# Single product counter for the seven-product up/gate stage, with revised waits around its PSUM copies, row stores and loop split

A Trainium2 kernel in raw Bass, reviewed for correctness before it was run.

## The reference

~~~python
import numpy as np
import jax
import jax.numpy as jnp
def _softmax(x, axis=-1):
    return jax.nn.softmax(x, axis=axis)
def _gelu(x):
    return jax.nn.gelu(x, approximate=True)
def _silu(x):
    return jax.nn.silu(x)
def _sigmoid(x):
    return jax.nn.sigmoid(x)
def _layernorm(x, axis=-1, eps=1e-05):
    m = jnp.mean(x, axis=axis, keepdims=True)
    v = jnp.var(x, axis=axis, keepdims=True)
    return (x - m) / jnp.sqrt(v + eps)
def _scatter_add(tgt, idx, src, axis=0):
    return tgt.at[idx].add(src)
def _segment_sum(src, seg, n):
    return jax.ops.segment_sum(src, seg, n)
kernel_name = 'mk_macaron_d1_jaxref_r4_d84acc'
def setup_inputs(seed: int=0):
    np.random.seed(seed)
    _w = jnp.asarray
    def _L0_attn_setup():
        import jax, jax.numpy as jnp
        import numpy as np
        D_MODEL = 512
        D_STATE = 64
        D_CONV = 4
        HEADDIM = 64
        NHEADS = D_MODEL // HEADDIM
        D_IN_PROJ = 2 * D_MODEL + 2 * D_STATE + NHEADS
        CONV_DIM = D_MODEL + 2 * D_STATE
        B = 2
        L = 256
        def _mamba_fwd(u, W_in, conv_w, conv_b, W_out, A_log, D_param, dt_bias):
            Bb, Ll, _ = u.shape
            proj = u @ W_in.T
            z, x, B_toks, C_toks, dt_toks = jnp.split(proj, [D_MODEL, 2 * D_MODEL, 2 * D_MODEL + D_STATE, 2 * D_MODEL + 2 * D_STATE], axis=-1)
            xBC = jnp.concatenate([x, B_toks, C_toks], axis=-1).transpose(0, 2, 1)
            xBC = jax.lax.conv_general_dilated(xBC, conv_w, window_strides=(1,), padding=[(D_CONV - 1, 0)], feature_group_count=CONV_DIM) + conv_b[None, :, None]
            xBC = jax.nn.silu(xBC.transpose(0, 2, 1))
            x, B_toks, C_toks = jnp.split(xBC, [D_MODEL, D_MODEL + D_STATE], axis=-1)
            A = -jnp.exp(A_log)
            dt = jax.nn.softplus(dt_toks + dt_bias)
            dA = jnp.exp(dt * A)
            xh = x.reshape(Bb, Ll, NHEADS, HEADDIM)
            def step(S, inp):
                dA_t, dt_t, B_t, C_t, x_t = inp
                S = S * dA_t[:, :, None, None] + jnp.einsum('bh,bn,bhp->bhpn', dt_t, B_t, x_t)
                y_t = jnp.einsum('bhpn,bn->bhp', S, C_t)
                return (S, y_t)
            S0 = jnp.zeros((Bb, NHEADS, HEADDIM, D_STATE), u.dtype)
            xs = (dA.transpose(1, 0, 2), dt.transpose(1, 0, 2), B_toks.transpose(1, 0, 2), C_toks.transpose(1, 0, 2), xh.transpose(1, 0, 2, 3))
            _, ys = jax.lax.scan(step, S0, xs)
            y = ys.transpose(1, 0, 2, 3) + D_param[None, None, :, None] * xh
            y = y * jax.nn.silu(z.reshape(Bb, Ll, NHEADS, HEADDIM))
            return y.reshape(Bb, Ll, D_MODEL) @ W_out.T
        key = jax.random.key(seed)
        ks = jax.random.split(key, 8)
        u = jax.random.normal(ks[0], (B, L, D_MODEL), jnp.float32)
        W_in = jax.random.normal(ks[1], (D_IN_PROJ, D_MODEL), jnp.float32) * 0.02
        conv_w = jax.random.normal(ks[2], (CONV_DIM, 1, D_CONV), jnp.float32) * 0.2
        conv_b = jnp.zeros((CONV_DIM,), jnp.float32)
        W_out = jax.random.normal(ks[3], (D_MODEL, D_MODEL), jnp.float32) * 0.02
        A_log = jnp.log(jax.random.uniform(ks[4], (NHEADS,), jnp.float32, 1.0, 16.0))
        D_param = jnp.ones((NHEADS,), jnp.float32)
        dt = jnp.exp(jax.random.uniform(ks[5], (NHEADS,), jnp.float32) * (np.float32(np.log(0.1)) - np.float32(np.log(0.001))) + np.float32(np.log(0.001)))
        dt = jnp.clip(dt, 0.0001)
        dt_bias = dt + jnp.log(-jnp.expm1(-dt))
        return dict(u=u, W_in=W_in, conv_w=conv_w, conv_b=conv_b, W_out=W_out, A_log=A_log, D_param=D_param, dt_bias=dt_bias)
    _L0_attn_in = _L0_attn_setup()
    def _L0_ffn_setup():
        import jax, jax.numpy as jnp
        import numpy as np
        D_MODEL = 512
        D_EXPERT = 2048
        EPS = 1e-08
        def ternary_quant(w):
            scale = jnp.mean(jnp.abs(w)) + EPS
            q = jnp.clip(jnp.round(w / scale), -1.0, 1.0) * scale
            return w + jax.lax.stop_gradient(q - w)
        key = jax.random.key(seed)
        k_x, k_up, k_gate, k_down = jax.random.split(key, 4)
        std_in = 1.0 / np.sqrt(D_MODEL)
        std_exp = 1.0 / np.sqrt(D_EXPERT)
        return {'x': jax.random.normal(k_x, (4, 512, D_MODEL), dtype=jnp.float32), 'W_up': jax.random.normal(k_up, (D_EXPERT, D_MODEL), dtype=jnp.float32) * std_in, 'W_gate': jax.random.normal(k_gate, (D_EXPERT, D_MODEL), dtype=jnp.float32) * std_in, 'W_down': jax.random.normal(k_down, (D_MODEL, D_EXPERT), dtype=jnp.float32) * std_exp}
    _L0_ffn_in = _L0_ffn_setup()
    _d = {'L0_attn_u': _L0_attn_in['u'], 'L0_attn_W_in': _L0_attn_in['W_in'], 'L0_attn_conv_w': _L0_attn_in['conv_w'], 'L0_attn_conv_b': _L0_attn_in['conv_b'], 'L0_attn_W_out': _L0_attn_in['W_out'], 'L0_attn_A_log': _L0_attn_in['A_log'], 'L0_attn_D_param': _L0_attn_in['D_param'], 'L0_attn_dt_bias': _L0_attn_in['dt_bias'], 'L0_ffn_W_up': _L0_ffn_in['W_up'], 'L0_ffn_W_gate': _L0_ffn_in['W_gate'], 'L0_ffn_W_down': _L0_ffn_in['W_down']}
    _x0 = _d['L0_attn_u']
    _d['L0_attn_u'] = jax.random.normal(jax.random.fold_in(jax.random.key(seed), 1), (2, 2048, 512), dtype=_x0.dtype)
    del _x0
    return _d
def reference(L0_attn_u, L0_attn_W_in, L0_attn_conv_w, L0_attn_conv_b, L0_attn_W_out, L0_attn_A_log, L0_attn_D_param, L0_attn_dt_bias, L0_ffn_W_up, L0_ffn_W_gate, L0_ffn_W_down):
    def _L0_attn_ref(u, W_in, conv_w, conv_b, W_out, A_log, D_param, dt_bias):
        import jax, jax.numpy as jnp
        import numpy as np
        D_MODEL = 512
        D_STATE = 64
        D_CONV = 4
        HEADDIM = 64
        NHEADS = D_MODEL // HEADDIM
        D_IN_PROJ = 2 * D_MODEL + 2 * D_STATE + NHEADS
        CONV_DIM = D_MODEL + 2 * D_STATE
        B = 2
        L = 256
        def _mamba_fwd(u, W_in, conv_w, conv_b, W_out, A_log, D_param, dt_bias):
            Bb, Ll, _ = u.shape
            proj = u @ W_in.T
            z, x, B_toks, C_toks, dt_toks = jnp.split(proj, [D_MODEL, 2 * D_MODEL, 2 * D_MODEL + D_STATE, 2 * D_MODEL + 2 * D_STATE], axis=-1)
            xBC = jnp.concatenate([x, B_toks, C_toks], axis=-1).transpose(0, 2, 1)
            xBC = jax.lax.conv_general_dilated(xBC, conv_w, window_strides=(1,), padding=[(D_CONV - 1, 0)], feature_group_count=CONV_DIM) + conv_b[None, :, None]
            xBC = jax.nn.silu(xBC.transpose(0, 2, 1))
            x, B_toks, C_toks = jnp.split(xBC, [D_MODEL, D_MODEL + D_STATE], axis=-1)
            A = -jnp.exp(A_log)
            dt = jax.nn.softplus(dt_toks + dt_bias)
            dA = jnp.exp(dt * A)
            xh = x.reshape(Bb, Ll, NHEADS, HEADDIM)
            def step(S, inp):
                dA_t, dt_t, B_t, C_t, x_t = inp
                S = S * dA_t[:, :, None, None] + jnp.einsum('bh,bn,bhp->bhpn', dt_t, B_t, x_t)
                y_t = jnp.einsum('bhpn,bn->bhp', S, C_t)
                return (S, y_t)
            S0 = jnp.zeros((Bb, NHEADS, HEADDIM, D_STATE), u.dtype)
            xs = (dA.transpose(1, 0, 2), dt.transpose(1, 0, 2), B_toks.transpose(1, 0, 2), C_toks.transpose(1, 0, 2), xh.transpose(1, 0, 2, 3))
            _, ys = jax.lax.scan(step, S0, xs)
            y = ys.transpose(1, 0, 2, 3) + D_param[None, None, :, None] * xh
            y = y * jax.nn.silu(z.reshape(Bb, Ll, NHEADS, HEADDIM))
            return y.reshape(Bb, Ll, D_MODEL) @ W_out.T
        return _mamba_fwd(u, W_in, conv_w, conv_b, W_out, A_log, D_param, dt_bias)
    def _L0_ffn_ref(x, W_up, W_gate, W_down):
        import jax, jax.numpy as jnp
        import numpy as np
        D_MODEL = 512
        D_EXPERT = 2048
        EPS = 1e-08
        def ternary_quant(w):
            scale = jnp.mean(jnp.abs(w)) + EPS
            q = jnp.clip(jnp.round(w / scale), -1.0, 1.0) * scale
            return w + jax.lax.stop_gradient(q - w)
        wu = ternary_quant(W_up)
        wg = ternary_quant(W_gate)
        wd = ternary_quant(W_down)
        up = jnp.einsum('bsd,ed->bse', x, wu)
        gate = jnp.einsum('bsd,ed->bse', x, wg)
        hidden = jax.nn.silu(up) * gate
        return jnp.einsum('bse,de->bsd', hidden, wd)
    x = L0_attn_u
    x = x + 0.5 * _L0_ffn_ref(_layernorm(x, axis=-1), L0_ffn_W_up, L0_ffn_W_gate, L0_ffn_W_down)
    x = x + _L0_attn_ref(_layernorm(x, axis=-1), L0_attn_W_in, L0_attn_conv_w, L0_attn_conv_b, L0_attn_W_out, L0_attn_A_log, L0_attn_D_param, L0_attn_dt_bias)
    x = x + 0.5 * _L0_ffn_ref(_layernorm(x, axis=-1), L0_ffn_W_up, L0_ffn_W_gate, L0_ffn_W_down)
    return x
_drawn_inputs = setup_inputs
def setup_inputs(seed=0):
    import zlib
    import numpy as np
    out = dict(_drawn_inputs(seed))
    spreads = {'L0_attn_conv_b': (0.0, 0.8), 'L0_attn_D_param': (1.0, 0.6)}
    factors = {'L0_attn_W_in': 3.683,
     'L0_attn_conv_w': 3.815,
     'L0_attn_W_out': 3.333,
     'L0_attn_A_log': 8.0,
     'L0_attn_dt_bias': 8.0}
    for name, (base, spread) in spreads.items():
        noise = np.random.default_rng([zlib.crc32(name.encode()), seed]).standard_normal(out[name].shape)
        drawn = base * np.exp(spread * noise) if base else spread * noise
        out[name] = jnp.asarray(drawn.astype(out[name].dtype))
    for name, factor in factors.items():
        out[name] = (out[name] * factor).astype(out[name].dtype)
    return out
~~~

## The kernel before

This version failed with a data race:

~~~text
RaceCondition: Single-core race (core 0)
WRITE(f1_gate_ps0) without proper synchronization with prior op READ(f1_gate_ps0) which is Activation instruction #103, but this WRITE is only synchronized with Activation instructions through #102.
Prior Instruction I-771 : ACT Activation wait:S[f1_p3_done]>=2 out=[dt.float32@f1_h_set+512:[[2048, 128], [1, 512]]] in=[dt.float32@f1_gate_ps0_set:[[512, 128], [1, 512]], 0, dt.float32@silu_scale_set:[[1, 128], [1, 1]], 0] func=ActivationFunctionType.Silu  update:S[f1_sil_done]++1
Current Instruction I-773 : ACT Activation wait:S[f1_p1_done]>=3 out=[dt.float32@f1_gate_ps0_set:[[512, 128], [1, 512]]] in=[dt.float32@f1_up_ps1_set:[[512, 128], [1, 512]], 0, 1, 0] func=ActivationFunctionType.Copy  update:S[f1_u1_done]++1
~~~

Parts that the change does not touch are left out, as marked.

~~~python
from contextlib import ExitStack
import concourse.bass as bass
from concourse import mybir
F32 = mybir.dt.float32
F16 = mybir.dt.float16
F8 = mybir.dt.float8e4
ALU = mybir.AluOpType
ACT = mybir.ActivationFunctionType
AX = mybir.AxisListType
P = 128
B, L, D, E = 2, 2048, 512, 2048
H, N, HD = 8, 64, 64
KD, KE = D // P, E // P
TG = 512
CH = TG // P
NG = B * L // TG
GB = NG // B
NCONV = (D + 2 * N) // P
TAPS = 4
DTW = 32
W_IN = 2 * D + 2 * N + H
LN_EPS, Q_EPS = 1e-5, 1e-8
XS = 2.0 ** 9
HS = 2.0 ** -5
HT, HE, HK = TG // 2, D // 2, KE // 2
AS = 2.0 ** 7
A_MIN = -200.0
def macaron_kernel(nc, u, w_up, w_gate, w_down, w_in, w_out, conv_w, conv_b, head_par, out):
    top = ExitStack()
    def sb(ctx, name, shape, dt=F32):
        return ctx.enter_context(nc.sbuf_tensor(name, shape, dt))
    def ps(ctx, name, shape, dt=F32):
        return ctx.enter_context(nc.psum_tensor(name, shape, dt))
    def sem(ctx, name):
        return ctx.enter_context(nc.semaphore(name))
    def sems(ctx, name, n):
        return [sem(ctx, f"{name}{i}") for i in range(n)]
    with top:
# ... lines 39 to 73 left out
        N_LATE = len(late_loads)
# ... lines 75 to 83 left out
        def ffn_part(tag, first):
            ctx = ExitStack()
            with ctx:
# ... lines 87 to 98 left out
                NC = 2 if first else 1
                A_ps, B_ps, C_ps, E_ps, G_ps = up_ps, gate_ps[0], gate_ps[1], tr_ps[0], tr_ps[1]
                rows = [[late[:, 3584 * b + 1792 * i:3584 * b + 1792 * (i + 1)].bitcast(F16)
                         .rearrange("p (c o d) -> p c o d", c=2, o=7) for i in range(2)] for b in range(2)]
# ... lines 103 to 113 left out
                turned = sem(ctx, tag + "turned")
                ug_done = sem(ctx, tag + "ug_done")
                sil_done = sem(ctx, tag + "sil_done")
                hid_done = sems(ctx, tag + "hid_done", 2)
                sum_step = sem(ctx, tag + "sum_step")
                hhi_done = sem(ctx, tag + "hhi_done")
                hla_done = sems(ctx, tag + "hla_done", 2)
                hlo_done = sems(ctx, tag + "hlo_done", 2)
                down_done = sem(ctx, tag + "down_done")
                res_done = sem(ctx, tag + "res_done")
                sp_free = sem(ctx, tag + "sp_free")
                pe_free = sem(ctx, tag + "pe_free")
                x_in = sem(ctx, tag + "x_in")
                x_out = rows_out if first else sem(ctx, tag + "x_out")
                p1_done, p2_done, p3_done, p4_done, p5_done, p6_done, p7_done = (sem(ctx, f"{tag}p{i}_done") for i in range(1, 8))
                u1_done = sem(ctx, tag + "u1_done")
                u2_done = sem(ctx, tag + "u2_done")
                u4_done = sem(ctx, tag + "u4_done")
                c22_done = sem(ctx, tag + "c22_done")
                c5_done = sem(ctx, tag + "c5_done")
                ln_step = sem(ctx, tag + "ln_step")
                rh_done = sem(ctx, tag + "rh_done")
                rl_done = sem(ctx, tag + "rl_done")
                st_turned = sem(ctx, tag + "st_turned")
# ... lines 138 to 177 left out
                TERNARY = ([(0, q, n, n + 256) for q in (0, 2) for n in (0, 256)]
# ... lines 179 to 182 left out
                N_TERN, T_EARLY, T_AFTER = len(TERNARY), 8, (1, 1, 1, 1, 1, 1, 1, 1, 2, 1, 2, 1, 2, 1, 1, 0)
                AT_DOWN = [n for n, piece in enumerate(TERNARY) if piece[0] == 2]
# ... lines 185 to 190 left out
                PRODUCT = dict(P1=(0, 1, ((0, 0), (0, 1), (1, 0), (1, 1))), P2=(1, 0, ((0, 0),)), P3=(2, 6, ((0, 1),)),
                               P4=(3, 2, ((1, 0),)), P5=(4, 3, ((0, 1), (1, 1))), P6=(5, 4, ((0, 1), (1, 0), (1, 1))),
                               P7=(6, 5, ((1, 0), (1, 1))))
                ORDER = ("P2", "P1", "P3", "P5", "P7", "P6", "P4")
                T_ORDER = ("P5", "P7", "P6", "P4")
                STEPS = [sum(len(PRODUCT[name][2]) for name in ORDER[:j + 1]) for j in range(7)]
                def down_at(g, name):
                    return after(7 * g + 1 + ORDER.index(name))
                def res_at(g, k):
                    return after(STEPS[-1] * g + k)
                BANK = (0, 1, 2, 0, 1, 0, 1)
                def bank(name):
                    n = BANK[ORDER.index(name)]
                    return up_ps[0][:, :] if n == 2 else down_ps[:, D * n:D * (n + 1)]
                def at_first(p):
                    return 3 if p < HK - 1 else 2
                def pair_of(g, p):
                    return HK * (g - NC) + p
                def sums_of(g, p):
                    return sums[p % 2 if g >= NC else 0]
                def sum_parts(g, p):
                    A12, A11, A22, A21 = (h[:, p % 2, k, :] for k in range(4))
                    return A11, A12, A21, A22, [sums_of(g, p)[:, k, :] for k in range(4)]
                def pair_sums_start(eng, ops, g, p):
                    A11, A12, A21, A22, (S1, S2, S3, S4) = sum_parts(g, p)
                    for half in range(2):
                        eng.wait_ge(hid_done[half], after(HK * g + p + 1))
                    if g >= NC:
                        eng.wait_ge(hlo_done[p % 2], after(HK // 2 * g + p // 2))
                        if p == 0:
# ... lines 221 to 239 left out
                with nc.Block() as block:
                    @block.sync
                    def _(sp):
                        start_counts(sp, [turned], done_before)
                        def turn(g):
                            sp.wait_ge(xnh_done, after(CH * g + CH))
                            sp.wait_ge(xnl_done, after(CH * g + CH))
                            sp.wait_ge(ug_done, after(KE * g))
                            sp.sem_inc(sp_free, 1)
                            for dst, src in zip(xtp, (xnh, xnl)):
                                sp.dma_start_transpose(dst.rearrange("p (n t) -> p n t", t=P),
                                                       src.rearrange("p c d -> p (c d)")).then_inc(turned, 16)
                        def turn_sums(g):
                            sp.wait_ge(rh_done, after(2 * (g - NC) + 2))
                            sp.wait_ge(rl_done, after(2 * (g - NC) + 2))
                            if g > NC:
                                sp.wait_ge(p4_done, after(pair_of(g, 0)))
                            sp.sem_inc(sp_free, 1)
                            for dst, src in zip(xst, rows[g % 2]):
                                sp.dma_start_transpose(dst.rearrange("p (n t) -> p n t", t=P),
                                                       src.rearrange("p c o d -> p (c o d)")).then_inc(st_turned, 16)
                        def load(g, src, at):
                            sp.dma_start(xa[:, slot(g), :, :], src[:, CH * at:CH * at + CH, :]).then_inc(x_in, 16)
                        def store(g):
                            sp.wait_ge(res_done, res_at(g, STEPS[-1]))
                            sp.dma_start(out_v[:, CH * g:CH * g + CH, :], xa[:, slot(g), :, :]).then_inc(x_out, 16)
                        if first:
                            load(0, u_v, 0)
# ... lines 268 to 270 left out
                                        sp.wait_ge(tr_done, after(KD))
                                    sp.dma_start(raw_q(w, q), raws[w][0][:, q * 2048:(q + 1) * 2048])\
                                      .then_inc(raw_in[4 * w + q], 16)
                            sp.wait_ge(x_in, 16)
                            load(1, u_v, 1)
                            turn(1)
                            sp.wait_ge(tern_done, N_TERN)
                            load(2, u_v, 2)
                        else:
                            sp.wait_ge(rows_out, 16 * NG)
                            sp.wait_ge(chunks_out, 16 * CH * 5)
                            load(2, out_v, 2)
                            sp.wait_ge(chunks_out, 16 * CH * NG)
                            load(1, out_v, 1)
                        for g in range(NG):
                            if NC <= g + 1 < NG:
                                turn_sums(g + 1)
                            if first and g + 1 == NG - 1:
                                sp.wait_ge(st_turned, 32 * (NG - NC))
                                sp.wait_ge(t_done, 4)
                                for dst, src in late_loads:
                                    sp.dma_start(dst, src[:, :]).then_inc(late_in, 16)
                            store(g)
                            if g + 3 < NG + first:
                                sp.wait_ge(x_out, 16 * (g + 1))
                                load(g + 3, *((u_v, g + 3) if first and g + 3 < NG else (out_v, (g + 3) % NG)))
                        if not first:
                            sp.wait_ge(x_out, 16 * NG)
                    @block.gpsimd
                    def _(pool):
                        start_counts(pool, [rstd_done, *hla_done, *hlo_done] + [sum_step] * first, done_before)
                        if first:
                            nc.gpsimd.memset(ones[:, :], 1.0).then_inc(const_done, 1)
                            nc.gpsimd.memset(neg_half[:, :], -0.5).then_inc(const_done, 1)
# ... lines 305 to 320 left out
                        def t_sums():
                            B11, B21, B22, T4, T1, T2, T3 = (wd[:, i, :, :] for i in range(7))
                            pool.wait_ge(tern_done, N_TERN)
                            for dst, a, b in ((T1, b12, B11), (T3, B22, b12), (T2, B22, T1), (T4, B21, T2)):
                                if dst is T4 or dst is T2:
                                    pool.wait_ge(t_done, 3 if dst is T4 else 1)
                                nc.gpsimd.tensor_tensor(dst, a, b, ALU.subtract, saturate=False).then_inc(t_done, 1)
                        def s_sum(i):
                            for n in range(2):
# ... lines 330 to 334 left out
                                dst, a, b, op = ((S1, A21, A22, ALU.add), (S3, A11, A21, ALU.subtract),
                                                 (S2, S1, A11, ALU.subtract), (S4, A12, S2, ALU.subtract))[i]
                                nc.gpsimd.tensor_tensor(dst, a, b, op, saturate=False).then_inc(s_done, 1)
                        def group(g, more_ln, between=None):
                            for p in range(HK):
# ... lines 340 to 355 left out
                            if first and g == 1:
                                s_sum(2)
                                s_sum(3)
                        def seven(g, ln):
                            for p in range(HK):
                                low_parts(g, p, 0, sums[p % 2])
# ... lines 362 to 373 left out
                    def _(act):
# ... lines 375 to 397 left out
                        def rows_high(g, c):
                            n = 2 * (g - NC) + c
                            if g - 2 >= NC:
                                act.wait_ge(st_turned, 32 * (g - 1 - NC))
                            if first and g < NC + 2 and c == 0:
                                act.wait_ge(t_done, 4)
# ... lines 404 to 408 left out
                        def silu(g, i):
                            if first and i < 2 and g == 0:
                                act.wait_ge(up_done, i + 1)
                            else:
                                act.wait_ge(ug_done, after(KE * g + i + 1))
                            act.wait_ge(hlo_done[i // 2 % 2], after(HK // 2 * g + i // 4))
                            nc.scalar.activation(halves(i, i // 2 % 2), two(up_ps[i % 2][:, :]), ACT.Silu,
                                                 scale=silu_scale[:, 0:1]).then_inc(sil_done, 1)
                        if first:
                            for w in range(2):
# ... lines 419 to 439 left out
                        def group(g, between=None):
                            for i in range(KE):
                                if between is None or i:
                                    silu(g, i)
                                if between is not None:
                                    between(i)
                                if i and i % 2 == 0:
                                    hid_high(g, i // 2 - 1)
                                    sums_high(g, i // 2 - 1)
                                if g == NC - 1 and i in (10, 13):
                                    rows_high(g + 1, (i - 10) // 3)
                            hid_high(g, HK - 1)
                            sums_high(g, HK - 1)
                            if between is not None:
                                high_rows(g + 1, 0, CH)
                            else:
                                for c in range(2):
                                    rows_high(g + 2, c)
                        def up_first(g, p):
                            act.wait_ge(p2_done, after(pair_of(g, p) + 1))
                            act.wait_ge(hlo_done[p % 2], after(HK // 2 * g + p // 2))
                            nc.scalar.activation(h[:, p % 2, 0:2, :], two(A_ps[p % 2][:, :]), ACT.Silu,
                                                 scale=silu_scale[:, 0:1]).then_inc(sil_done, 1)
                        def up_second(g, p):
                            act.wait_ge(p3_done, after(pair_of(g, p) + 1))
                            nc.scalar.activation(h[:, p % 2, 2:4, :], two(B_ps[:, :]), ACT.Silu,
                                                 scale=silu_scale[:, 0:1]).then_inc(sil_done, 1)
                        def copy_p1(g, p):
                            act.wait_ge(p1_done, after(pair_of(g, p) + 1))
                            if p == 0:
                                act.wait_ge(hid_done[0], after(HK * g))
                            nc.scalar.activation(B_ps[:, :], A_ps[p % 2][:, :], ACT.Copy).then_inc(u1_done, 1)
                        def copy_u2(g, p):
                            act.wait_ge(p6_done, after(pair_of(g, p) + 1))
                            for half in range(2 if p == 0 else 1):
                                act.wait_ge(hid_done[half], after(HK * g + p))
                            nc.scalar.activation(C_ps[:, :], B_ps[:, :], ACT.Copy).then_inc(u2_done, 1)
                        def copy_p5(g, p):
                            act.wait_ge(p5_done, after(pair_of(g, p) + 1))
                            act.wait_ge(c22_done, after(pair_of(g, p)))
                            nc.scalar.activation(p5_sb, E_ps[:, :], ACT.Copy).then_inc(c5_done, 1)
                        def seven(g):
                            copy_p1(g, 0)
                            copy_p5(g, 0)
                            for p in range(HK):
                                up_first(g, p)
                                copy_u2(g, p)
                                if p:
# ... lines 488 to 494 left out
                            sums_high(g, HK - 1)
                            if g + 2 < NG:
                                for c in range(2):
                                    rows_high(g + 2, c)
                            if first and g == NG - 1:
                                for k in range(KD):
                                    copy_transposed(k)
                        if first:
# ... lines 503 to 505 left out
                            group(0, w_down_sums)
                        group(NC - 1)
                        for g in range(NC, NG):
                            seven(g)
                    @block.vector
                    def _(dve):
# ... lines 512 to 572 left out
                        def rows_low(g, c):
                            dve.wait_ge(rh_done, after(2 * (g - NC) + c + 1))
                            hi, lo = (rows[g % 2][i][:, c, :, :] for i in range(2))
                            for to, src, of in ((lo[:, 0:2, :], two(tr_ps[0][:, :]), hi[:, 0:2, :]),
# ... lines 577 to 584 left out
                        def hidden(g, i):
                            dve.wait_ge(sil_done, after(KE * g + i + 1))
                            if first and i < 2 and g == 0:
                                dve.wait_ge(ug_done, after(i + 1))
                            at = halves(i, i // 2 % 2)
                            nc.vector.scalar_tensor_tensor(at, at, hid_scale[:, 0:1], two(gate_ps[i % 2][:, :]),
                                                           ALU.mult, ALU.mult).then_inc(hid_done[i % 2], 1)
                        def add_product(g, name):
                            j = ORDER.index(name)
                            dve.wait_ge(down_done, down_at(g, name))
                            for n, (row, column) in enumerate(PRODUCT[name][2]):
                                if n == 0 and j:
# ... lines 597 to 607 left out
                        def group(g, between=None):
                            for i in range(KE):
# ... lines 610 to 612 left out
                                if between is not None:
# ... lines 614 to 617 left out
                                    if i == 8:
                                        dve.wait_ge(stat_done, after(CH * (g + 1) + CH))
                                        dve.wait_ge(sil_done, after(KE * g + i + 1))
                                        variance(g + 1)
                                    continue
# ... lines 623 to 640 left out
                            for name in ORDER:
                                add_product(g, name)
                                if name in ("P1", "P3"):
                                    c = 0 if name == "P1" else 2
                                    normalize_rows(g + 1, c, c + 2)
                                    low_rows(g + 1, c, c + 2)
                        def up_sum(g, p):
                            n = pair_of(g, p)
                            dve.wait_ge(u2_done, after(n + 1))
                            dve.wait_ge(c5_done, after(n + 1))
                            nc.vector.tensor_tensor(B_ps[:, :], B_ps[:, :], p5_sb, ALU.add).then_inc(u4_done, 1)
                        def gate_sum(g, p):
                            dve.wait_ge(p7_done, after(pair_of(g, p) + 1))
                            nc.vector.tensor_tensor(G_ps[:, :], C_ps[:, :], p5_sb, ALU.add).then_inc(c22_done, 1)
                        def hidden_second(g, p):
                            dve.wait_ge(sil_done, after(KE * g + 2 * p + 2))
                            dve.wait_ge(c22_done, after(pair_of(g, p) + 1))
                            at = h[:, p % 2, 2:4, :]
                            nc.vector.scalar_tensor_tensor(at, at, hid_scale[:, 0:1], two(G_ps[:, :]), ALU.mult, ALU.mult)\
                              .then_inc(hid_done[1], 1)
                        def hidden_first(g, p):
                            dve.wait_ge(p4_done, after(pair_of(g, p) + 1))
                            dve.wait_ge(sil_done, after(KE * g + 2 * p + 1))
                            at = h[:, p % 2, 0:2, :]
                            nc.vector.scalar_tensor_tensor(at, at, hid_scale[:, 0:1], two(C_ps[:, :]), ALU.mult, ALU.mult)\
                              .then_inc(hid_done[0], 1)
                        def seven(g):
                            ln = g + 2 if g + 2 < NG else NG if first and g == NG - 1 else None
                            for p in range(HK):
                                if p:
                                    pair_sums(dve, nc.vector, g, p - 1)
# ... lines 672 to 679 left out
                                hidden_first(g, p)
                                if ln == NG and p == HK - 1:
                                    normalize(NG, 0, CH, lambda c: xn[:, c, :], xn_done)
                            pair_sums(dve, nc.vector, g, HK - 1)
                            add_products(g, ln if ln != NG else None)
                        if first:
                            dve.wait_ge(x_in, 16)
# ... lines 687 to 703 left out
                        def ternary(n):
# ... lines 705 to 717 left out
                            nc.vector.scalar_tensor_tensor(dst, src, half[:, w:w + 1], m, ALU.is_gt, ALU.subtract,
                                                           saturate=False)\
                              .then_inc(tern_done, 1)
                        def last_weights(e):
# ... lines 722 to 729 left out
                        if first:
# ... lines 731 to 737 left out
                                if n == 4:
                                    weight_scale(1)
                                ternary(n)
                            group(0, last_weights)
                        group(NC - 1)
                        for g in range(NC, NG):
                            seven(g)
                    @block.tensor
                    def _(pe):
                        start_counts(pe, [ug_done, down_done, p1_done, p2_done, p3_done, p4_done, p5_done, p6_done, p7_done]
                                     + ([tr_done] if first else []), done_before)
                        def transposes(n, k):
                            if k == 0:
                                pe.wait_ge(xn_done, after(n + 1))
                                if n:
                                    pe.wait_ge(xnl_done, after(2 * CH))
                                    pe.wait_ge(c5_done, after(pair_of(NG, 0)))
                                    pe.wait_ge(hid_done[1], after(HK * NG))
                            pe.wait_ge(xlo_done[k % 2], after(2 * n + k // 2))
                            for c in range(CH):
# ... lines 758 to 760 left out
                        def up_gate(g, i):
# ... lines 762 to 765 left out
                            up_or_gate(i, 0)
                            up_or_gate(i, 1).then_inc(ug_done, 1)
                        def up_or_gate(i, which):
                            e, w, acc = block_of(i), (wu, wg)[which], (up_ps, gate_ps)[which][i % 2]
# ... lines 770 to 778 left out
                        def product(g, name, m, p0=0, p1=HK):
                            weight, kind, _ = PRODUCT[name]
                            j = ORDER.index(name)
                            if m == 0 and p0 == 0:
                                if BANK[j] == 2:
                                    pe.wait_ge(sil_done, after(KE * (g + 1) - 1))
                                else:
                                    before = [k for k in range(j) if BANK[k] == BANK[j]]
# ... lines 787 to 794 left out
                            if first and m == 0 and p0 == 0:
                                pe.wait_ge(tern_done, N_TERN)
                                if name in T_ORDER:
                                    pe.wait_ge(t_done, 1 + T_ORDER.index(name))
                            at = bank(name)[:, m * HE:(m + 1) * HE]
                            for p in range(p0, p1):
# ... lines 801 to 804 left out
                            if m == 1:
                                last.then_inc(down_done, 1)
                        def down(g, filled, leave):
                            product(g, "P2", 0, filled, HK - 1)
                            product(g, "P1", 0, filled, HK - 1)
                            product(g, "P3", 0, 0, HK - 1)
                            if leave:
                                transposes(1, 0)
# ... lines 813 to 822 left out
                        def group(g, between=None):
                            for i in range(KE):
                                if between is None or i > 3:
                                    up_gate(g, i)
                                if between is not None:
                                    between(i)
                            down(g, 0, False)
                        SEVEN = dict(P1=(wu[:, 0:2, :], 0), P2=(wu[:, 2:4, :], 1), P3=(ws[:, 3, :, :], 4), P4=(wg[:, 2:4, :], 6),
                                     P5=(ws[:, 0, :, :], 2), P6=(ws[:, 1, :, :], 5), P7=(ws[:, 2, :, :], 3))
                        def of_pair(p, name, acc, fresh):
                            w, o = SEVEN[name]
                            pe.sem_inc(pe_free, 1)
                            for j, e in enumerate((p + HK, p)):
                                for k in range(2):
                                    for part in range(2):
                                        last = nc.tensor.matmul(acc[:, j * HT:(j + 1) * HT], w[:, k, e * P:(e + 1) * P],
                                                                xop[part][:, o, k, :, :],
                                                                start=(fresh and (j, k, part) == (0, 0, 0)),
                                                                stop=(k, part) == (1, 1), skip_group_check=True)
                            return last
                        def p1(g, p):
                            n = pair_of(g, p)
                            if p == 0:
                                pe.wait_ge(st_turned, 32 * (g - NC + 1))
                                pe.wait_ge(res_done, res_at(g - 1, STEPS[ORDER.index("P3")]))
                            pe.wait_ge(sil_done, after(KE * g + 2 * p - 3 if p > 1 else KE * g))
                            of_pair(p, "P1", A_ps[p % 2], True).then_inc(p1_done, 1)
                        def p2(g, p):
                            pe.wait_ge(u1_done, after(pair_of(g, p) + 1))
                            of_pair(p, "P2", A_ps[p % 2], False).then_inc(p2_done, 1)
                        def p5(g, p, rows_too):
                            if p == 0 and rows_too:
                                pe.wait_ge(rl_done, after(2 * (g - NC) + 4))
                            pe.wait_ge(c5_done, after(pair_of(g, p)))
                            of_pair(p, "P5", E_ps, True).then_inc(p5_done, 1)
                        def p6(g, p):
                            pe.wait_ge(u1_done, after(pair_of(g, p) + 1))
                            of_pair(p, "P6", B_ps, False).then_inc(p6_done, 1)
                        def p7(g, p):
                            pe.wait_ge(u2_done, after(pair_of(g, p) + 1))
                            of_pair(p, "P7", C_ps, False).then_inc(p7_done, 1)
                        def p3(g, p):
                            pe.wait_ge(u4_done, after(pair_of(g, p) + 1))
                            of_pair(p, "P3", B_ps, False).then_inc(p3_done, 1)
                        def p4(g, p):
                            pe.wait_ge(c22_done, after(pair_of(g, p) + 1))
                            of_pair(p, "P4", C_ps, False).then_inc(p4_done, 1)
                        def seven(g, rows_too, leave):
                            FILL = 4
                            if first:
                                pe.wait_ge(s_done, 8)
                            p1(g, 0)
                            p5(g, 0, rows_too)
                            p2(g, 0)
                            for p in range(HK):
                                p6(g, p)
                                if p < HK - 1:
                                    p1(g, p + 1)
                                else:
                                    product(g, "P2", 0, 0, FILL)
                                p7(g, p)
                                if p == HK - 1:
                                    product(g, "P1", 0, 0, FILL)
                                p3(g, p)
                                if p < HK - 1:
# ... lines 888 to 894 left out
                        if first:
                            def weight_sum(w):
# ... lines 897 to 899 left out
                                nc.tensor.matmul(down_ps[:, 2 * HE * (w % 2):2 * HE * (w % 2) + 4], ones[:, :], wsum[:, w, :],
                                                 start=True, stop=True).then_inc(sum_done, 1)
                            def last_sum(i):
                                if i == 1:
# ... lines 904 to 907 left out
                                    for k in range(2):
                                        pe.wait_ge(sil_done, after(k + 1))
                                        up_or_gate(k + 2, 0)
                                        if k == 0:
                                            weight_sum(1)
                                    for k in range(2):
                                        up_or_gate(k, 1).then_inc(ug_done, 1)
                                if i in (2, 3):
                                    pe.wait_ge(hid_done[i % 2], after(1))
                                    up_or_gate(i, 1).then_inc(ug_done, 1)
                                if i == 5:
                                    weight_sum(2)
                            for k in range(KD):
                                transposes(0, k)
                            weight_sum(0)
                            group(0, last_sum)
                        group(NC - 1)
                        with pe.Fori(NC, NG - 2) as g:
                            seven(g, True, False)
                        seven(NG - 2, False, False)
                        seven(NG - 1, False, first)
        def ssm_part():
            ctx = ExitStack()
            with ctx:
                xpad = sb(ctx, "s_xpad", [P, TAPS - 1 + TG])
                hist = sb(ctx, "s_hist", [P, B, NCONV, TAPS - 1])
                xc = sb(ctx, "s_xc", [P, B, NCONV, TG])
                cc = sb(ctx, "s_cc", [P, B, TG])
                zs = sb(ctx, "s_zs", [P, B, KD, TG])
# ... lines 937 to 1024 left out
                N_SET = 8
                W_TR, W_BC, W_DTA, W_ALL = (0, 1, 2, 3), 4, 5, 16
                CONV = (4, 0, 1, 2, 3)
                FIRST, LAST, BEHIND = (0, 0), (GB - 1, 1), (GB, 0)
# ... lines 1029 to 1036 left out
                SP_STEPS, SP_HALF = 17, 9
# ... lines 1038 to 1060 left out
                def all_groups(eng, group):
                    with eng.Fori(0, GB - 1) as j:
                        for b in range(B):
                            group((j, b), follower((j, b)), (j + 1, b))
                    group((GB - 1, 0), LAST, None)
                    group(LAST, None, BEHIND)
                with nc.Block() as block:
                    @block.sync
                    def _(sp):
# ... lines 1070 to 1075 left out
                            sp.wait_ge(xn_done, after(order(f)))
                            sp.dma_start(xa[:, 2, :, :], out_v[:, bass.ds(tile(f, 0), CH), :]).then_inc(x_in, 16)
                        def load_chunk(f, c):
                            sp.dma_start(xa[:, 0, c, :], out_v[:, bass.ds(tile(f, c), 1), :]).then_inc(r_in, 16)
                        def store_chunk(g, c):
                            q = CH * order(g) + c
                            sp.wait_ge(res_done, after(q + 1))
                            sp.dma_start(out_v[:, bass.ds(tile(g, c), 1), :], xa[:, 0, c, :]).then_inc(chunks_out, 16)
                        start_counts(sp, [], done_before)
                        sp.wait_ge(rows_out, 16 * (NG - 1))
                        load((0, 1))
                        for c in range(CH):
                            load_chunk(FIRST, c)
                        sp.wait_ge(rows_out, 16 * NG)
                        move_c(FIRST)
                        def group(g, front, ahead):
                            if ahead is not None:
                                load(ahead)
                            if front is not None:
                                move_c(front)
                            for c in range(CH):
                                store_chunk(g, c)
                                if front is not None:
                                    sp.wait_ge(chunks_out, 16 * (CH * order(g) + c + 1))
                                    load_chunk(front, c)
                        all_groups(sp, group)
                        sp.wait_ge(cc_in, 32 * NG)
                    @block.gpsimd
                    def _(pool):
# ... lines 1105 to 1639 left out
def kernel(L0_attn_u, L0_attn_W_in, L0_attn_conv_w, L0_attn_conv_b, L0_attn_W_out, L0_attn_A_log, L0_attn_D_param,
# ... lines 1641 to 1650 left out
    arrays = dict(
# ... lines 1652 to 1659 left out
        head_par=np.ascontiguousarray(np.tile(np.concatenate(
# ... lines 1661 to 1663 left out
    args = [nc.dram_tensor("in_" + n, a.shape, mybir.dt.from_np(a.dtype), kind="ExternalInput").ap()
            for n, a in arrays.items()]
    res = nc.dram_tensor("res", (B * L, D), F32, kind="ExternalOutput").ap()
# ... lines 1667 to 1670 left out
~~~

## The change

The feed-forward stage computes up and gate together as seven block products per pair of expert chunks. The change replaces seven completion semaphores with one, `p_done`, whose threshold `product_at` derives from the order in which the tensor engine issues the products. It orders the ScalarE copy of P1 into `B_ps` after the previous SiLU has read that bank. Row stores now complete one at a time, so later waits on them can go, and group `NG - 2` joins the tensor-engine loop with its row wait.

~~~diff
--- before.py
+++ after.py
@@ -124,9 +124,9 @@
                 sp_free = sem(ctx, tag + "sp_free")
                 pe_free = sem(ctx, tag + "pe_free")
                 x_in = sem(ctx, tag + "x_in")
                 x_out = rows_out if first else sem(ctx, tag + "x_out")
-                p1_done, p2_done, p3_done, p4_done, p5_done, p6_done, p7_done = (sem(ctx, f"{tag}p{i}_done") for i in range(1, 8))
+                p_done = sem(ctx, tag + "p_done")
                 u1_done = sem(ctx, tag + "u1_done")
                 u2_done = sem(ctx, tag + "u2_done")
                 u4_done = sem(ctx, tag + "u4_done")
                 c22_done = sem(ctx, tag + "c22_done")
@@ -205,8 +205,15 @@
                 def at_first(p):
                     return 3 if p < HK - 1 else 2
                 def pair_of(g, p):
                     return HK * (g - NC) + p
+                def product_at(g, name, p):
+                    turn_of = ("P6", "P1", "P7", "P3", "P5", "P4", "P2")
+                    if name in ("P1", "P5", "P2"):
+                        n = 3 + 7 * (p - 1) + turn_of.index(name) if p else ("P1", "P5", "P2").index(name)
+                    else:
+                        n = 3 + 7 * p + (turn_of if p < HK - 1 else ("P6", "P7", "P3", "P4")).index(name)
+                    return after(7 * HK * (g - NC) + n + 1)
                 def sums_of(g, p):
                     return sums[p % 2 if g >= NC else 0]
                 def sum_parts(g, p):
                     A12, A11, A22, A21 = (h[:, p % 2, k, :] for k in range(4))
@@ -252,9 +259,9 @@
                         def turn_sums(g):
                             sp.wait_ge(rh_done, after(2 * (g - NC) + 2))
                             sp.wait_ge(rl_done, after(2 * (g - NC) + 2))
                             if g > NC:
-                                sp.wait_ge(p4_done, after(pair_of(g, 0)))
+                                sp.wait_ge(p_done, product_at(g - 1, "P4", HK - 1))
                             sp.sem_inc(sp_free, 1)
                             for dst, src in zip(xst, rows[g % 2]):
                                 sp.dma_start_transpose(dst.rearrange("p (n t) -> p n t", t=P),
                                                        src.rearrange("p c o d -> p (c o d)")).then_inc(st_turned, 16)
@@ -276,10 +283,8 @@
                             turn(1)
                             sp.wait_ge(tern_done, N_TERN)
                             load(2, u_v, 2)
                         else:
-                            sp.wait_ge(rows_out, 16 * NG)
-                            sp.wait_ge(chunks_out, 16 * CH * 5)
                             load(2, out_v, 2)
                             sp.wait_ge(chunks_out, 16 * CH * NG)
                             load(1, out_v, 1)
                         for g in range(NG):
@@ -290,10 +295,11 @@
                                 sp.wait_ge(t_done, 4)
                                 for dst, src in late_loads:
                                     sp.dma_start(dst, src[:, :]).then_inc(late_in, 16)
                             store(g)
+                            if g < NG - 1:
+                                sp.wait_ge(x_out, 16 * (g + 1))
                             if g + 3 < NG + first:
-                                sp.wait_ge(x_out, 16 * (g + 1))
                                 load(g + 3, *((u_v, g + 3) if first and g + 3 < NG else (out_v, (g + 3) % NG)))
                         if not first:
                             sp.wait_ge(x_out, 16 * NG)
                     @block.gpsimd
@@ -455,28 +461,29 @@
                             else:
                                 for c in range(2):
                                     rows_high(g + 2, c)
                         def up_first(g, p):
-                            act.wait_ge(p2_done, after(pair_of(g, p) + 1))
+                            act.wait_ge(p_done, product_at(g, "P2", p))
                             act.wait_ge(hlo_done[p % 2], after(HK // 2 * g + p // 2))
                             nc.scalar.activation(h[:, p % 2, 0:2, :], two(A_ps[p % 2][:, :]), ACT.Silu,
                                                  scale=silu_scale[:, 0:1]).then_inc(sil_done, 1)
                         def up_second(g, p):
-                            act.wait_ge(p3_done, after(pair_of(g, p) + 1))
+                            act.wait_ge(p_done, product_at(g, "P3", p))
                             nc.scalar.activation(h[:, p % 2, 2:4, :], two(B_ps[:, :]), ACT.Silu,
                                                  scale=silu_scale[:, 0:1]).then_inc(sil_done, 1)
                         def copy_p1(g, p):
-                            act.wait_ge(p1_done, after(pair_of(g, p) + 1))
+                            act.wait_ge(p_done, product_at(g, "P1", p))
                             if p == 0:
                                 act.wait_ge(hid_done[0], after(HK * g))
+                            act.wait_ge(sil_done, after(KE * g + 2 * p))
                             nc.scalar.activation(B_ps[:, :], A_ps[p % 2][:, :], ACT.Copy).then_inc(u1_done, 1)
                         def copy_u2(g, p):
-                            act.wait_ge(p6_done, after(pair_of(g, p) + 1))
+                            act.wait_ge(p_done, product_at(g, "P6", p))
                             for half in range(2 if p == 0 else 1):
                                 act.wait_ge(hid_done[half], after(HK * g + p))
                             nc.scalar.activation(C_ps[:, :], B_ps[:, :], ACT.Copy).then_inc(u2_done, 1)
                         def copy_p5(g, p):
-                            act.wait_ge(p5_done, after(pair_of(g, p) + 1))
+                            act.wait_ge(p_done, product_at(g, "P5", p))
                             act.wait_ge(c22_done, after(pair_of(g, p)))
                             nc.scalar.activation(p5_sb, E_ps[:, :], ACT.Copy).then_inc(c5_done, 1)
                         def seven(g):
                             copy_p1(g, 0)
@@ -649,18 +656,18 @@
                             dve.wait_ge(u2_done, after(n + 1))
                             dve.wait_ge(c5_done, after(n + 1))
                             nc.vector.tensor_tensor(B_ps[:, :], B_ps[:, :], p5_sb, ALU.add).then_inc(u4_done, 1)
                         def gate_sum(g, p):
-                            dve.wait_ge(p7_done, after(pair_of(g, p) + 1))
+                            dve.wait_ge(p_done, product_at(g, "P7", p))
                             nc.vector.tensor_tensor(G_ps[:, :], C_ps[:, :], p5_sb, ALU.add).then_inc(c22_done, 1)
                         def hidden_second(g, p):
                             dve.wait_ge(sil_done, after(KE * g + 2 * p + 2))
                             dve.wait_ge(c22_done, after(pair_of(g, p) + 1))
                             at = h[:, p % 2, 2:4, :]
                             nc.vector.scalar_tensor_tensor(at, at, hid_scale[:, 0:1], two(G_ps[:, :]), ALU.mult, ALU.mult)\
                               .then_inc(hid_done[1], 1)
                         def hidden_first(g, p):
-                            dve.wait_ge(p4_done, after(pair_of(g, p) + 1))
+                            dve.wait_ge(p_done, product_at(g, "P4", p))
                             dve.wait_ge(sil_done, after(KE * g + 2 * p + 1))
                             at = h[:, p % 2, 0:2, :]
                             nc.vector.scalar_tensor_tensor(at, at, hid_scale[:, 0:1], two(C_ps[:, :]), ALU.mult, ALU.mult)\
                               .then_inc(hid_done[0], 1)
@@ -743,9 +750,9 @@
                         for g in range(NC, NG):
                             seven(g)
                     @block.tensor
                     def _(pe):
-                        start_counts(pe, [ug_done, down_done, p1_done, p2_done, p3_done, p4_done, p5_done, p6_done, p7_done]
+                        start_counts(pe, [ug_done, down_done, p_done]
                                      + ([tr_done] if first else []), done_before)
                         def transposes(n, k):
                             if k == 0:
                                 pe.wait_ge(xn_done, after(n + 1))
@@ -845,29 +852,29 @@
                             if p == 0:
                                 pe.wait_ge(st_turned, 32 * (g - NC + 1))
                                 pe.wait_ge(res_done, res_at(g - 1, STEPS[ORDER.index("P3")]))
                             pe.wait_ge(sil_done, after(KE * g + 2 * p - 3 if p > 1 else KE * g))
-                            of_pair(p, "P1", A_ps[p % 2], True).then_inc(p1_done, 1)
+                            of_pair(p, "P1", A_ps[p % 2], True).then_inc(p_done, 1)
                         def p2(g, p):
                             pe.wait_ge(u1_done, after(pair_of(g, p) + 1))
-                            of_pair(p, "P2", A_ps[p % 2], False).then_inc(p2_done, 1)
+                            of_pair(p, "P2", A_ps[p % 2], False).then_inc(p_done, 1)
                         def p5(g, p, rows_too):
                             if p == 0 and rows_too:
                                 pe.wait_ge(rl_done, after(2 * (g - NC) + 4))
                             pe.wait_ge(c5_done, after(pair_of(g, p)))
-                            of_pair(p, "P5", E_ps, True).then_inc(p5_done, 1)
+                            of_pair(p, "P5", E_ps, True).then_inc(p_done, 1)
                         def p6(g, p):
                             pe.wait_ge(u1_done, after(pair_of(g, p) + 1))
-                            of_pair(p, "P6", B_ps, False).then_inc(p6_done, 1)
+                            of_pair(p, "P6", B_ps, False).then_inc(p_done, 1)
                         def p7(g, p):
                             pe.wait_ge(u2_done, after(pair_of(g, p) + 1))
-                            of_pair(p, "P7", C_ps, False).then_inc(p7_done, 1)
+                            of_pair(p, "P7", C_ps, False).then_inc(p_done, 1)
                         def p3(g, p):
                             pe.wait_ge(u4_done, after(pair_of(g, p) + 1))
-                            of_pair(p, "P3", B_ps, False).then_inc(p3_done, 1)
+                            of_pair(p, "P3", B_ps, False).then_inc(p_done, 1)
                         def p4(g, p):
                             pe.wait_ge(c22_done, after(pair_of(g, p) + 1))
-                            of_pair(p, "P4", C_ps, False).then_inc(p4_done, 1)
+                            of_pair(p, "P4", C_ps, False).then_inc(p_done, 1)
                         def seven(g, rows_too, leave):
                             FILL = 4
                             if first:
                                 pe.wait_ge(s_done, 8)
@@ -921,11 +928,10 @@
                                 transposes(0, k)
                             weight_sum(0)
                             group(0, last_sum)
                         group(NC - 1)
-                        with pe.Fori(NC, NG - 2) as g:
+                        with pe.Fori(NC, NG - 1) as g:
                             seven(g, True, False)
-                        seven(NG - 2, False, False)
                         seven(NG - 1, False, first)
         def ssm_part():
             ctx = ExitStack()
             with ctx:
@@ -1081,9 +1087,8 @@
                             q = CH * order(g) + c
                             sp.wait_ge(res_done, after(q + 1))
                             sp.dma_start(out_v[:, bass.ds(tile(g, c), 1), :], xa[:, 0, c, :]).then_inc(chunks_out, 16)
                         start_counts(sp, [], done_before)
-                        sp.wait_ge(rows_out, 16 * (NG - 1))
                         load((0, 1))
                         for c in range(CH):
                             load_chunk(FIRST, c)
                         sp.wait_ge(rows_out, 16 * NG)
~~~

## The check

The check is the build for the chip, then a run in the instruction-level simulator with its race detector on. The run must end, and the outputs must be finite and agree with the reference within bounds. The ways it can end:

A. it passes
B. a data race: two accesses to the same memory (SBUF, PSUM or DRAM) that nothing orders, a PSUM bank conflict among them
C. a semaphore race: a wait that different increments can meet, or an increment or clear that is not ordered with a wait and can change what the wait sees
D. deadlock or hang: instructions wait on each other for ever, whether the build finds the cycle, the simulator stops, or the run times out
E. NaN or inf turns up in an output or on the way
F. wrong values: finite, but they differ from the reference by more than the check allows
G. a read of memory that was never written or still holds another tile's data, or an access out of bounds
H. the build refuses the kernel: no space, an operand or instruction that the hardware rules do not allow, or a check of the builder such as low-precision accumulation
I. the chip stops the program with an error

## The review, before the run

**Reported race.** ACT runs `up_second(g, p)`, which reads `B_ps`, then `copy_p1(g, p+1)`, which overwrites it.
- `up_first(p)` brings `sil_done` to 2p+1 and `up_second(p)` to 2p+2, above KE·g.
- `copy_p1(g, p)` now has `act.wait_ge(sil_done, after(KE * g + 2 * p))`, which is exactly `up_second(p-1)`.
- At p=0 it is the last SiLU of the previous group (2·HK = KE).
- The increment comes earlier on ACT itself, so no cycle forms.

**`product_at` against PE order.** The prologue is P1, P5, P2 (0–2). A trip with p<7 issues P6(p), P1(p+1), P7(p), P3(p), P5(p+1), P4(p), P2(p+1). The last trip issues P6, P7, P3, P4.
- The total is 3+7·7+4 = 56 = 7·HK, so the group base `7 * HK * (g - NC)` is right.
- P1 of p+1 gets 3+7p+1, which matches.
- P4 of pair 7 gets 55, a wait of 56. `turn_sums(g)` therefore waits for every product of group g-1, as before.
- `p_done` has one producer in program order, and `start_counts` gives it one starting increment like the others.
- The tail of the PE trip (P5, P4, P2) is not shown. The order fits the dependencies: P4 needs `c22_done` and P2 needs the next `u1_done`, so P5 is the natural filler.

**Other PSUM banks.**
- A: `p1(p)` waits for sil 2p-3, which is `up_first(p-2)`. At p=0 it also waits for the P3 residual, which shares `up_ps[0]`. Safe.
- B: copy, P6 (`u1_done`), `copy_u2` read, `up_sum` (`u2_done`), P3 (`u4_done`), SiLU. Closed.
- C: `copy_u2(p)` waits for `hid_done[0]` of `hidden_first(p-1)`. P7 waits for u2, P4 for c22. Safe.
- E: P5 waits for `c5_done`. At p=0 `rows_low` must have left `tr_ps[0]`.
- G: `gate_sum(p)` follows `hidden_second(p-1)` through P7 → `copy_u2` → `hid_done[0]`, provided the hidden DVE lines put `hidden_second` before `hidden_first`.
- `p5_sb`: `copy_p5` waits for the previous `c22_done`. Safe.

**Loop split.** For g=NG-2, `p5` now waits for `rl_done` at 2(NG-2-NC)+4 = 2(NG-NC). Those rows are produced at the end of DVE `seven(NG-3)`, before PE needs them, and the total equals the wait. The old split left this read of `tr_ps[0]` without an explicit wait. Group NG-1 has no later rows, so False is right there.

**Written bits.** P1 and P5 start fresh. B and C accumulate onto ACT data with `start=False`. The Trainium skill's PSUM page says engine writes leave the bits alone; earlier `group()` gate matmuls set them on both banks and nothing clears them afterwards. Safe.

**SP waits.** In the first part, `if g < NG - 1` carries SP to `rows_out` 112 = 16·7, with one store in flight at a time.
- The SSM part's removed wait was the same number. Its early loads need groups 0 and 4 in DRAM and slot 0, apparently released by store 6; all are covered.
- `rows_out` 128 is still waited on in the SSM part, so the second part may drop it.
- The SSM chunk loop waits up to 16·28 before its last group, which covers the removed 16·20. The last four stores are met by the full 16·32.

**Algebra.** U2=P1+P6 goes to C. B+P5+P3 is the second up half, C+P7+P5 the second gate half, and C+P7+P4 the first, with T4 = B21−T2 giving the plus sign. The weight sums stay within ±4, exact in fp8.

**Least trust.** The remaining pairs and groups of `seven`: the earlier run stopped at the first pair. The hidden waits on the two `sums` buffers, the hidden PE tail and any leftover `p1_done`–`p7_done` name cannot be confirmed. If it fails, another unordered access there is likeliest.

A 0.60, B 0.16, C 0.06, D 0.05, E 0.02, F 0.05, G 0.02, H 0.03, I 0.01

Forecast: A.

## The result

The version passed the check. It also gave the right result on a Trainium2 chip.

## Why

The earlier run names the pair of accesses. The prior read, I-771, writes `f1_h_set+512` and waits `f1_p3_done` >= 2. A row of `h` is 2·4·256 = 2048 elements, so offset 512 is `h[:, 0, 2:4, :]`, which is `up_second` of an even pair. The current write, I-773, reads `f1_up_ps1`, which is `A_ps[1]`, so it is `copy_p1` of an odd pair. Thresholds 2 and 3 fit pairs 0 and 1 of group `NC` with one starting increment.

Both instructions run on ACT, in that code order, and both touch `B_ps` (`gate_ps[0]`). The detector did not accept engine order alone: the write was ordered only through Activation #102, and the read was #103.

**The added order.** `act.wait_ge(sil_done, after(KE * g + 2 * p))` in `copy_p1` closes this. `up_second(g, p-1)` is SiLU number `KE * g + 2 * p`. A wait one lower would have been met by `up_first(g, p-1)`, and the same read would have stayed unordered. The wait cannot block ACT for ever, because the message itself places the read before the write in code order.

**One counter for seven products.** `product_at` counts three products in the prologue, seven in each trip with `p < HK - 1`, and four in the last trip. That is 3 + 7·7 + 4 = 56 = 7·HK, the group stride it uses. All increments come from PE. The Trainium skill's tensor-engine page says matmuls complete in program order, so a count names a product.

- Using the seven-entry order for the last trip would give P4 the threshold 58 against a total of 56.
- In code order DVE's `hidden_first(g, HK-1)` comes before the residual adds of group g, and PE's `p1(g+1, 0)` is the first product that would raise the count.
- `hidden_first` would wait for products that PE cannot issue before `res_done` rises, so the kernel would hang. This is worked out, not run.

**PSUM accumulation onto copied data.** P6 and P7 run with `start=False` onto data that ACT wrote. The Trainium skill's PSUM page says such writes do not change the written bits. The earlier `group` trips wrote both gate banks with matmuls, and later fresh products go to `A_ps`, `E_ps`, `down_ps` and `up_ps`. The values came out right in the simulator and on the chip.

**Loop split.** `pe.Fori(NC, NG - 1)` now gives group `NG - 2` the wait `rl_done` >= 2(NG−2−NC)+4 = 2(NG−NC). That is the full number of row pieces, the last two of them made in the DVE and ACT work of group `NG - 3`. Extending the loop to `NG` would ask for two more than exist and hang; not run.

**Row stores.** SP now passes `x_out` 16·(g+1) for every g below `NG - 1`, so in the first part it has met 112 before the state-space part begins. The removed `rows_out` wait was that same number. Before the change, the first part waited only for g up to 5, so stores 6 and 7 could both be counting on one semaphore when 112 was tested. The earlier run did not get as far as a report on this.

**Not settled.** The tail of the PE trip, most of DVE's `seven`, and the `sums` waits are left out. The pass is consistent with a trip order that agrees with `product_at`, but does not show the lines. Several edits were made together, so only the `sil_done` wait is tied to a reported fault. Whether each of the others was needed was not run.

## On a chip

A simulator pass leaves open how the real engines overlap. Here a right result on a Trainium2 chip is reported. It does not by itself show that every ordering holds at other timings.

## The review in hindsight

The forecast was right. The deciding step was the count for the reported bank: `up_second(p)` brings `sil_done` to 2p+2, so the wait in `copy_p1` lands "exactly" on `up_second(p-1)`. The second was the walk through `product_at`, which reached 56 per group and matched the shorter last trip.

There is one unsupported step in the algebra. "T4 = B21−T2 giving the plus sign" matches a line of `t_sums`, whose operands, apart from `b12`, are views of `wd`. Those serve the down products in `PRODUCT`. The P4 of `seven` takes `wg[:, 2:4, :]` and entry 6 of `xop`, and the lines that form that operand are left out. The sign there was assumed rather than read. The change does not touch it, so the forecast did not suffer.

"The earlier run stopped at the first pair" is also slightly loose: the flagged write belongs to pair 1, and its prior read to pair 0.

The claim that the new wait forms no cycle was correct, and could have rested on the tool message, which lists I-771 as the prior instruction.

## What to carry to other kernels

When an engine overwrites a bank that the same engine read earlier, look for a wait, direct or through other engines, on the completion count of the reader or of a later compute instruction of that engine, or for an explicit drain, and check that the number covers the last reader and not only the one before it. When several semaphores are merged into one counter, write out the producer's issue order with its prologue and its shortened last trip, and check that each group's total equals the stride in the formula. When a wait is dropped, find the earlier wait in the same engine's program that already reaches that count.
